# A change to a kernel

A Trainium2 kernel in raw Bass. Each change is traced through the code before it is run; then its result is given, and at the end why.

## The kernel

This version passes the check below. Lines that stand in the diff are not repeated here, as marked.

~~~python
from contextlib import ExitStack
import concourse.bass as bass
# ... lines 3 to 8 stand in the diff
AX = mybir.AxisListType
P = 128
B = 1024
T = B // P
S = 16
D = 16
Q = S * D
F = 39
K = 16
H = D
R = 8
GF = P // (2 * R)
G = -(-F // GF)
W = GF * R
HP = H // 2
# ... lines 24 to 64 stand in the diff
        def psum(name, shape, dt=F32):
            return ctx.enter_context(nc.psum_tensor(name, shape, dt))
# ... lines 67 to 76 stand in the diff
        alpha_r = sb("alpha_r", [P, 2, G, K])
        w_sb = sb("w_sb", [P, 2, H])
        hv_sb = sb("hv_sb", [P, 2])
        wbd = sb("wbd", [P, 2, H, K])
        a1_sb = sb("a1_sb", [W, 2, 2, P])
        a1t_sb = sb("a1t_sb", [P, 2, 2, P])
        coef = sb("coef", [P, G, HP, 2, K])
        w1_sb = sb("w1_sb", [P, 2, N1])
        w1d_sb = sb("w1d_sb", [DC, N1])
        w2_sb = sb("w2_sb", [P, M1, N2])
        w3_sb = sb("w3_sb", [P, M2])
# ... lines 88 to 97 stand in the diff
        z_sb = sb("z_sb", [P, 2, 2, P])
        h1_sb = sb("h1_sb", [P, M1, P])
        h2_sb = sb("h2_sb", [P, M2, P])
        y_sb = sb("y_sb", [P, T])
        xp = [psum(f"xp{i}", [P, HP, P]) for i in range(2)]
        ep = psum("ep", [P, 4, P])
# ... lines 104 to 121 stand in the diff
        a1_done = sem("a1_done")
        a1_copied = sem("a1_copied")
        a1t_done = sem("a1t_done")
# ... lines 125 to 134 stand in the diff
        z_done = sem("z_done")
        z_ready = sem("z_ready")
        h1_done = sem("h1_done")
        h1_ready = sem("h1_ready")
        h2_done = sem("h2_done")
        h2_ready = sem("h2_ready")
# ... lines 141 to 154 stand in the diff
            sp.dma_start(x0_sb[:, 2:T, :], x0_v[:, 2:T, :]).then_inc(s_x0[1], 16)
            sp.dma_start(w1_sb[:], w_top1_z.rearrange("(q p) n -> p q n", p=P)).then_inc(s_w1, 16)
            sp.dma_start(w1d_sb[:], w_top1_d).then_inc(s_w1, 16)
            sp.dma_start(dense_sb[:], dense_t).then_inc(s_w1, 16)
            sp.dma_start(b1_sb[:], b_top1).then_inc(s_w1, 16)
            sp.dma_start(w2_sb[:], w_top2.rearrange("(m p) n -> p m n", p=P)).then_inc(s_w2, 16)
            sp.dma_start(w3_sb[:], w_top3).then_inc(s_w2, 16)
            sp.dma_start(b2_sb[:], b_top2).then_inc(s_w2, 16)
            sp.wait_ge(y_ready, T)
            sp.dma_start(out.rearrange("(p t) o -> p (t o)", t=T), y_sb[:]).then_inc(s_out, 16)
# ... lines 165 to 241 stand in the diff
                                            coef[:, g, pair, :, :].rearrange("p h k -> p (h k)"),
# ... lines 243 to 265 stand in the diff
                                                start=(k == 0), stop=(k == M1 - 1))
                last.then_inc(h2_done, 1)
            def layer3(t):
                pe.wait_ge(h2_ready, t + 1)
                for k in range(M2):
# ... lines 271 to 303 stand in the diff
            steps = [0]
            def step(ins):
# ... lines 306 to 317 stand in the diff
                last = nc.vector.scalar_tensor_tensor(
                    out=wbd[:, dh, :, :], in0=w_sb[:, dh, :].unsqueeze(2).broadcast_to([P, H, K]),
# ... lines 320 to 337 stand in the diff
                s = (slot + g) % 2
# ... lines 339 to 351 stand in the diff
        def _(act):
# ... lines 353 to 360 stand in the diff
                for dh in range(2):
# ... lines 362 to 369 stand in the diff
                last.then_inc(coef_ready, 1)
            def repeat_x0(t, slot, gs):
                for g in gs:
                    if g == 0 and isinstance(t, int) and t < 3:
                        act.wait_ge(s_x0[min(t, 2) // 2], 16)
                    if g == 0 and not (isinstance(t, int) and t < 2):
                        act.wait_ge(xt_done, (t - 1) * G)
                    n = min(GF, F - g * GF)
                    src = x0_sb[:, bass.ds(t, 1), g * GF * H:(g * GF + n) * H]
# ... lines 379 to 405 stand in the diff
            def relu1(t):
                act.wait_ge(h1_done, t + 1)
                for m in range(M1):
                    last = nc.scalar.activation(h1_sb[:, m, :], hp1[:, m, :], ACT.Relu, bias=b1_sb[:, m:m + 1])
                last.then_inc(h1_ready, 1)
            def relu2(t):
                act.wait_ge(h2_done, t + 1)
                for m in range(M2):
                    last = nc.scalar.activation(h2_sb[:, m, :], h2_ps[:, m, :], ACT.Relu, bias=b2_sb[:, m:m + 1])
                last.then_inc(h2_ready, 1)
            def copy_y(t):
# ... lines 417 to 446 stand in the diff
            copy_y(T - 1)
def kernel(**inputs):
    import numpy as np
    import ml_dtypes
    import concourse.bacc as bacc
    from concourse.bass_utils import run_bass_kernel_spmd as run
    nc = bacc.Bacc("TRN2", target_bir_lowering=False, num_devices=1)
    arrays = {}
    def give(name, a):
        a = np.ascontiguousarray(a)
        arrays["in_" + name] = a
        return nc.dram_tensor("in_" + name, a.shape, mybir.dt.from_np(a.dtype), kind="ExternalInput").ap()
    dense = np.asarray(inputs["dense_ctx"])
    w_top1 = np.asarray(inputs["W_top1"])
    ids = give("ids", inputs["ids"])
    tables = [give(f"tbl_{f}", inputs[f"tbl_{f}"]) for f in range(S)]
    x0 = give("r_x0", inputs["r_x0"])
    w_top1_z = give("w_top1_z", w_top1[0:K * H].reshape(K, H, N1).transpose(1, 0, 2).reshape(K * H, N1))
    w_top1_d = give("w_top1_d", w_top1[K * H:])
    b_top1 = give("b_top1", np.asarray(inputs["b_top1"]).reshape(M1, P).T)
    w_top2 = give("w_top2", inputs["W_top2"])
    b_top2 = give("b_top2", np.asarray(inputs["b_top2"]).reshape(M2, P).T)
    w_top3 = give("w_top3", np.asarray(inputs["W_top3"]).reshape(M2, P).T)
    dense_t = give("dense_t", dense.reshape(P, T, DC).transpose(2, 1, 0).reshape(DC, B))
    w_dk = give("w_dk", np.asarray(inputs["L0_rec_w"]).transpose(2, 0, 1).reshape(D * K, H))
    hv_dk = give("hv_dk", np.asarray(inputs["L0_rec_hv"])[:, :, 0].T.reshape(2, P).T)
# ... lines 473 to 479 stand in the diff
    i = np.arange(GF)[None, None, None, :, None]
# ... lines 481 to 494 stand in the diff
~~~

## The check

Each version is built for the chip and then run in the instruction-level simulator with its race detector on. The run must end, and the outputs must be finite and agree with the reference within bounds. A version can fail by a data race, a semaphore race, a deadlock, NaN or inf, wrong values, a read of memory that it has not written, or a refusal by the build. The simulator fills memory that was never written with NaN and refuses most reads of bytes that still belong to an earlier tile.

## Change 1, to the kernel above

~~~diff
--- before.py
+++ after.py
@@ -3,6 +3,7 @@
 from concourse import mybir
 F32 = mybir.dt.float32
 BF16 = mybir.dt.bfloat16
+F16 = mybir.dt.float16
 I32 = mybir.dt.int32
 ALU = mybir.AluOpType
 ACT = mybir.ActivationFunctionType
@@ -24,41 +25,37 @@
 N1, N2 = 512, 256
 M1, M2 = N1 // P, N2 // P
 DC = 16
-EPAD = 272
-def windows():
+EPAD = Q + 2 * R
+GA = 3
+FIELDS_A = 10
+LP = 125
+LMAX = 10
+T2 = T // 2
+HB = T2 * P
+def window_grid():
     width = S * K
-    starts = []
-    for i in range(F):
-        first, last = width * i // F, (width * i + width - 1) // F
-        starts.append((max(0, last - R + 1), min(first, Q - R)))
-    return starts
-def window_runs():
-    bounds = windows()
-    runs, i = [], 0
-    while i < F:
-        best = (1, 1, bounds[i][0], 0)
-        for q0 in range(bounds[i][0], bounds[i][1] + 1):
-            for step in (6, 7):
-                n = 0
-                while i + n < F:
-                    q = q0 + 13 * (n // 2) + step * (n % 2)
-                    if not bounds[i + n][0] <= q <= bounds[i + n][1]:
-                        break
-                    n += 1
-                n -= n % 2
-                if n > best[0]:
-                    best = (n, n // 2, q0, step)
-        runs.append((i, best[1], best[2], best[3], best[0]))
-        i += best[0]
-    return runs
-def window_starts():
-    starts = []
-    for field, pairs, q0, step, n in window_runs():
-        starts += [q0 + 13 * (m // 2) + step * (m % 2) for m in range(n)]
-    return starts
+    grid = []
+    for g in range(G):
+        fields = range(g * GF, min((g + 1) * GF, F))
+        bounds = [(max(0, (width * i + width - 1) // F - R + 1), width * i // F) for i in fields]
+        fits = [(q0, step) for q0 in range(bounds[0][0], bounds[0][1] + 1) for step in (6, 7)
+                if all(lo <= q0 + 13 * (n // 2) + step * (n % 2) <= hi for n, (lo, hi) in enumerate(bounds))]
+        grid.append(fits[0])
+    return grid
+GRID = window_grid()
+assert GRID[GA][0] >= FIELDS_A * D - R and GRID[GA - 1][0] + 13 * 3 + 7 + R <= FIELDS_A * D
+def small_tables(rows):
+    return [(f, n // LP) for f, n in enumerate(rows) if n % LP == 0 and n <= LP * LMAX]
 def tower(nc, ids, tables, x0, w_top1_z, w_top1_d, b_top1, w_top2, b_top2, w_top3, dense_t,
-          w_dk, hv_dk, alpha, meets, consts, out):
-    runs = window_runs()
+          w_dk, hv_dk, alpha, meets, consts, small, out):
+    NS = len(small)
+    AT = [sum(j for f, j in small[:n]) for n in range(NS + 1)]
+    SLOTS = AT[NS]
+    large = [f for f in range(S) if f not in [f for f, j in small]]
+    large_a = [f for f in large if f < FIELDS_A]
+    large_b = [f for f in large if f >= FIELDS_A]
+    late = [[n for n in (2 * t, 2 * t + 1) if n < NS] for t in range(3)]
+    assert sum(len(n) for n in late) == NS
     with ExitStack() as ctx:
         def sb(name, shape, dt=F32):
             return ctx.enter_context(nc.sbuf_tensor(name, shape, dt))
@@ -67,10 +64,12 @@
         def sem(name):
             return ctx.enter_context(nc.semaphore(name))
         ids_sb = sb("ids_sb", [P, T, S], I32)
-        cst = sb("cst", [P, P + K + 2])
+        ids_f = sb("ids_f", [P, T, S])
+        cst = sb("cst", [P, P + K + 2 + SLOTS])
         ident = cst[:, 0:P]
         same_k = cst[:, P:P + K]
         of_h = cst[:, P + K:P + K + 2]
+        slot_row = cst[:, P + K + 2:]
         meets_sb = sb("meets_sb", [P, G, D, W], BF16)
         alpha_sb = sb("alpha_sb", [P, G, K])
         alpha3 = sb("alpha3", [P, G, 3, K], BF16)
@@ -88,10 +87,14 @@
         b1_sb = sb("b1_sb", [P, M1])
         b2_sb = sb("b2_sb", [P, M2])
         dense_sb = sb("dense_sb", [DC, B])
+        tab_sb = sb("tab_sb", [LP, SLOTS, D])
+        tab3 = sb("tab3", [LP, SLOTS, 3, D], BF16)
+        tab_r = sb("tab_r", [LP, SLOTS, D])
+        ids_bc = sb("ids_bc", [LP, NS, B], F16)
+        onehot = sb("onehot", [LP, SLOTS, HB], BF16)
         x0_sb = sb("x0_sb", [P, T, F * H])
         x_rep = sb("x_rep", [P, 2, G, H, GF, R])
-        e_sb = sb("e_sb", [P, 2, EPAD])
-        e_win = sb("e_win", [P, 2, G * W])
+        e_sb = sb("e_sb", [P, T, EPAD])
         e_both = sb("e_both", [P, 2, G, 2, W])
         et_sb = sb("et_sb", [P, 2, G, P])
         x_sb = sb("x_sb", [P, 2, HP, P])
@@ -104,18 +107,28 @@
         hp1 = psum("hp1", [P, M1, P])
         zp = psum("zp", [P, 4, P])
         mp = psum("mp", [P, 4, P])
-        e4_ps, y_ps, h2_ps = mp[:, 0, :], mp[:, 1, 0:1], mp[:, 2:4, :]
+        y_ps, h2_ps = ep[:, GA, 0:1], mp[:, 2:4, :]
         s_ids = sem("s_ids")
-        s_pad = sem("s_pad")
-        rep_pad = sem("rep_pad")
         s_cst = sem("s_cst")
         s_meets = sem("s_meets")
         s_alpha = sem("s_alpha")
         s_w = sem("s_w")
+        s_tab = sem("s_tab")
         s_w1 = sem("s_w1")
         s_w2 = sem("s_w2")
         s_x0 = [sem("s_x0_0"), sem("s_x0_1")]
-        s_e = [sem("s_e_0"), sem("s_e_1")]
+        s_ea = [sem("s_ea_0"), sem("s_ea_1")]
+        s_eb = [sem("s_eb_0"), sem("s_eb_1")]
+        e_pad = sem("e_pad")
+        rep_pad = sem("rep_pad")
+        ids_cast = sem("ids_cast")
+        bc_done = sem("bc_done")
+        bc_copied = sem("bc_copied")
+        tab_step = sem("tab_step")
+        tab_ready = sem("tab_ready")
+        oh_ready = sem("oh_ready")
+        oh_done = sem("oh_done")
+        oh_taken = sem("oh_taken")
         split_step = sem("split_step")
         alpha_split = sem("alpha_split")
         wbd_ready = sem("wbd_ready")
@@ -125,10 +138,12 @@
         a1t_copied = sem("a1t_copied")
         coef_done = sem("coef_done")
         coef_ready = sem("coef_ready")
-        act_step = sem("act_step")
-        win_ready = sem("win_ready")
-        et_done = sem("et_done")
-        et_ready = sem("et_ready")
+        wina_ready = sem("wina_ready")
+        winb_ready = sem("winb_ready")
+        eta_done = sem("eta_done")
+        etb_done = sem("etb_done")
+        eta_ready = sem("eta_ready")
+        etb_ready = sem("etb_ready")
         rep_ready = sem("rep_ready")
         xt_done = sem("xt_done")
         x_ready = sem("x_ready")
@@ -141,14 +156,24 @@
         y_done = sem("y_done")
         y_ready = sem("y_ready")
         s_out = sem("s_out")
-        def a1_bank(g, dh):
-            bank = xp[g % 2][0:W, 4 * dh:4 * dh + 4, :].rearrange("p c b -> p (c b)")
-            return bank[:, 0:8 * 3 * K].rearrange("p (d s k) -> p d s k", s=3, k=K)
+        def flat(bank):
+            return bank.rearrange("p a b -> p (a b)")
+        def a1_bank(dh):
+            return flat([zp, mp][dh][0:W])[:, 0:8 * 3 * K].rearrange("p (d s k) -> p d s k", s=3, k=K)
+        def bc_bank(half):
+            return xp[0][:, 4 * half:4 * half + 4, :]
+        def oh_bank(half, n):
+            bank = xp[1][:, 4 * (n % 2):4 * (n % 2) + 4, :] if half == 0 else hp1[:]
+            at = 0 if half == 0 else T2 * 3 * D * (n % 2)
+            return flat(bank)[:, at:at + T2 * 3 * D].rearrange("p (t s d) -> p t s d", s=3, d=D)
         block = ctx.enter_context(nc.Block())
         @block.sync
         def _(sp):
             sp.dma_start(ids_sb[:], ids.rearrange("(p t) f -> p t f", t=T)).then_inc(s_ids, 16)
             sp.dma_start(alpha_sb[:], alpha.rearrange("(g n) k -> n g k", n=P)).then_inc(s_alpha, 16)
+            for n, (f, j) in enumerate(small):
+                sp.dma_start(tab_sb[:, AT[n]:AT[n + 1], :],
+                             tables[f].rearrange("(p j) d -> p j d", j=j)).then_inc(s_tab, 16)
             sp.dma_start(meets_sb[:], meets).then_inc(s_meets, 16)
             x0_v = x0.rearrange("(p t) i h -> p t (i h)", t=T)
             sp.dma_start(x0_sb[:, 0:2, :], x0_v[:, 0:2, :]).then_inc(s_x0[0], 16)
@@ -165,77 +190,105 @@
             sp.wait_ge(s_out, 16)
         @block.gpsimd
         def _(pool):
-            nc.gpsimd.memset(e_win[:, :, F * R:], 0.0).then_inc(s_pad, 1)
+            nc.gpsimd.memset(e_sb[:, :, Q:], 0.0).then_inc(e_pad, 1)
             nc.gpsimd.memset(x_rep[:, :, G - 1, :, F - (G - 1) * GF:, :], 0.0).then_inc(rep_pad, 1)
             pool.wait_ge(s_ids, 16)
             for t in range(T):
-                if t >= 2:
-                    pool.wait_ge(win_ready, t - 1)
-                for f in range(S):
-                    pool.indirect_dma_start(e_sb[:, t % 2, f * D:(f + 1) * D], None, tables[f],
-                                            bass.IndirectOffsetOnAxis(ids_sb[:, t, f:f + 1], 0)).then_inc(s_e[t % 2], 16)
+                for s_e, fields in ((s_ea, large_a), (s_eb, large_b)):
+                    if t >= 2:
+                        pool.wait_ge(s_e[t % 2], 16 * len(fields) * (t // 2))
+                    for f in fields:
+                        pool.indirect_dma_start(e_sb[:, t, f * D:(f + 1) * D], None, tables[f],
+                                                bass.IndirectOffsetOnAxis(ids_sb[:, t, f:f + 1], 0))\
+                            .then_inc(s_e[t % 2], 16)
         @block.tensor
         def _(pe):
+            def spread_ids(n):
+                f = small[n][0]
+                for half in range(2):
+                    if n >= 1:
+                        pe.wait_ge(bc_copied, 2 * (n - 1) + half + 1)
+                    for c in range(T2):
+                        last = nc.tensor.transpose(bc_bank(half)[:, c, :],
+                                                   ids_f[:, T2 * half + c, f:f + 1].broadcast_to([P, P]), ident)
+                    last.then_inc(bc_done, 1)
+            def look_up(half, n):
+                pe.wait_ge(oh_ready, half * NS + n + 1)
+                if half == 0 and n >= 2:
+                    pe.wait_ge(oh_taken, n - 1)
+                for c in range(T2):
+                    for j in range(AT[n], AT[n + 1]):
+                        last = nc.tensor.matmul(oh_bank(half, n)[:, c, :, :], onehot[:, j, c * P:(c + 1) * P],
+                                                tab3[:, j, :, :], start=(j == AT[n]), stop=(j == AT[n + 1] - 1))
+                last.then_inc(oh_done, 1)
             def a1(g):
-                if g >= 2:
-                    pe.wait_ge(a1_copied, g - 1)
+                if g >= 1:
+                    pe.wait_ge(a1_copied, g)
                 for d in range(D):
-                    last = nc.tensor.matmul(a1_bank(g, d // 8)[:, d % 8, :, :], meets_sb[:, g, d, :],
+                    last = nc.tensor.matmul(a1_bank(d // 8)[:, d % 8, :, :], meets_sb[:, g, d, :],
                                             alpha3[:, g, :, :], start=True, stop=True)
                 last.then_inc(a1_done, 1)
-            def a1t_and_coef(g):
+            def a1_turn(g):
                 pe.wait_ge(a1_copied, g + 1)
                 if g >= 1:
                     pe.wait_ge(a1t_copied, g)
                 for dh in range(2):
                     last = nc.tensor.transpose(ep[:, dh, 0:W], a1_sb[:, g % 2, dh, :], ident[0:W, 0:W])
                 last.then_inc(a1t_done, 1)
+            def coefficients(g):
                 pe.wait_ge(a1t_copied, g + 1)
                 if g >= 1:
                     pe.wait_ge(coef_ready, g)
                 for dh in range(2):
-                    last = nc.tensor.matmul(hp1[:, 0:2, :].rearrange("p a b -> p (a b)"),
-                                            a1t_sb[:, g % 2, dh, :], wbd[:, dh, :, :],
+                    last = nc.tensor.matmul(flat(hp1[:, 0:2, :]), a1t_sb[:, g % 2, dh, :], wbd[:, dh, :, :],
                                             start=(dh == 0), stop=(dh == 1))
                 last.then_inc(coef_done, 1)
+            pe.wait_ge(s_cst, 16)
+            pe.wait_ge(ids_cast, 1)
+            spread_ids(0)
+            spread_ids(1)
             pe.wait_ge(s_meets, 16)
             pe.wait_ge(alpha_split, 1)
-            a1(0)
-            pe.wait_ge(s_cst, 16)
+            pe.wait_ge(tab_ready, 1)
             pe.wait_ge(wbd_ready, 1)
-            for g in range(G):
-                if g + 1 < G:
-                    a1(g + 1)
-                a1t_and_coef(g)
-            pe.wait_ge(a1_copied, G)
-            pe.wait_ge(coef_ready, G)
-            pe.wait_ge(s_w1, 64)
-            pe.wait_ge(s_w2, 48)
+            for n in range(max(NS, G + 1)):
+                if n < G:
+                    a1(n)
+                if n < NS:
+                    look_up(0, n)
+                if n < G:
+                    a1_turn(n)
+                if n + 2 < NS:
+                    spread_ids(n + 2)
+                if n < G:
+                    coefficients(n)
+            pe.wait_ge(bc_copied, 2 * NS)
+            pe.wait_ge(oh_taken, NS)
             def x0_turn(t, slot, g):
                 pe.wait_ge(rep_ready, t * G + g + 1)
                 if not (isinstance(t, int) and t == 0 and g < 2):
                     pe.wait_ge(x_ready, t * G + (g - 1))
-                if isinstance(t, int) and t == 0 and g < 2:
-                    pe.wait_ge(a1_copied, G)
                 for pair in range(HP):
                     last = nc.tensor.transpose(
                         xp[(slot + g) % 2][:, pair, :],
                         x_rep[:, slot, g, 2 * pair:2 * pair + 2, :, :].rearrange("p h i r -> p (h i r)"), ident)
                 last.then_inc(xt_done, 1)
-            def window_turn(t, slot):
-                pe.wait_ge(win_ready, t + 1)
-                if not (isinstance(t, int) and t == 0):
-                    pe.wait_ge(et_ready, 2 * t)
-                if not (isinstance(t, int) and t == 0):
-                    pe.wait_ge(z_ready, t)
-                for g in range(G):
-                    dst = ep[:, g, :] if g < 4 else e4_ps
-                    last = nc.tensor.transpose(dst, e_both[:, slot, g, :, :].rearrange("p h w -> p (h w)"), ident)
-                last.then_inc(et_done, 1)
+            def windows_a(t, slot):
+                pe.wait_ge(wina_ready, t + 1)
+                if not (isinstance(t, int) and t < 2):
+                    pe.wait_ge(y_ready, t - 1)
+                for g in range(GA):
+                    last = nc.tensor.transpose(ep[:, g, :], e_both[:, slot, g, :, :].rearrange("p h w -> p (h w)"),
+                                               ident)
+                last.then_inc(eta_done, 1)
+            def windows_b(t, slot):
+                pe.wait_ge(winb_ready, t + 1)
+                for g in range(GA, G):
+                    last = nc.tensor.transpose(mp[:, g - GA, :],
+                                               e_both[:, slot, g, :, :].rearrange("p h w -> p (h w)"), ident)
+                last.then_inc(etb_done, 1)
             def z_sum(t, slot, g):
                 pe.wait_ge(x_ready, t * G + g + 1)
-                if g == 0 and not (isinstance(t, int) and t == 0):
-                    pe.wait_ge(z_ready, t)
                 for pair in range(HP):
                     zh, c = pair // 4, pair % 4
                     last = nc.tensor.matmul(zp[32 * c:32 * c + 32, zh, :],
@@ -243,23 +296,19 @@
                                             x_sb[:, (slot + g) % 2, pair, :],
                                             start=(g == 0 and zh == 0), stop=(g == G - 1), skip_group_check=True)
                 last.then_inc(z_done, 1)
-            def layer1(t, slot, ms):
-                if 0 in ms:
-                    pe.wait_ge(z_ready, t + 1)
-                for m in ms:
+            def layer1(t, slot):
+                pe.wait_ge(z_ready, t + 1)
+                for m in range(M1):
                     cols = slice(m * P, (m + 1) * P)
                     nc.tensor.matmul(hp1[:, m, :], w1_sb[:, 0, cols], z_sb[:, slot, 0, :], start=True, stop=False)
                     nc.tensor.matmul(hp1[:, m, :], w1_sb[:, 1, cols], z_sb[:, slot, 1, :], start=False, stop=False)
                     last = nc.tensor.matmul(hp1[:, m, :], w1d_sb[:, cols], dense_sb[:, bass.ds(t * P, P)],
                                             start=False, stop=True)
-                if M1 - 1 in ms:
-                    last.then_inc(h1_done, 1)
-            def layer2(t):
+                last.then_inc(h1_done, 1)
+            def layer2(t, windows=True):
                 pe.wait_ge(h1_ready, t + 1)
-                if isinstance(t, int) and t == T - 1:
-                    pe.wait_ge(y_ready, t)
-                else:
-                    pe.wait_ge(et_ready, 2 * (t + 2))
+                if windows:
+                    pe.wait_ge(etb_ready, t + 2)
                 for m in range(M2):
                     for k in range(M1):
                         last = nc.tensor.matmul(h2_ps[:, m, :], w2_sb[:, k, m * P:(m + 1) * P], h1_sb[:, k, :],
@@ -271,33 +320,49 @@
                     last = nc.tensor.matmul(y_ps, h2_sb[:, k, :], w3_sb[:, k:k + 1],
                                             start=(k == 0), stop=(k == M2 - 1))
                 last.then_inc(y_done, 1)
-            def chunk(t, slot, first=False):
-                x0_turn(t, slot, 0)
-                x0_turn(t, slot, 1)
-                window_turn(t, slot)
+            def chunk(t, slot, first=False, last=False, looked_up=0):
+                windows_a(t, slot)
                 if not first:
-                    layer1(t - 1, 1 - slot, [0, 1])
+                    if looked_up:
+                        pe.wait_ge(oh_taken, looked_up)
+                    layer1(t - 1, 1 - slot)
+                windows_b(t, slot)
                 z_sum(t, slot, 0)
                 x0_turn(t, slot, 2)
-                if not first:
-                    layer1(t - 1, 1 - slot, [2, 3])
                 z_sum(t, slot, 1)
                 x0_turn(t, slot, 3)
                 z_sum(t, slot, 2)
                 x0_turn(t, slot, 4)
                 if not first:
                     layer2(t - 1)
+                if isinstance(t, int) and t < len(late):
+                    if first:
+                        pe.wait_ge(coef_ready, G)
+                    for n in late[t]:
+                        look_up(1, n)
                 z_sum(t, slot, 3)
+                if not last:
+                    x0_turn(t + 1, 1 - slot, 0)
                 z_sum(t, slot, 4)
+                if not last:
+                    x0_turn(t + 1, 1 - slot, 1)
                 if not first:
                     layer3(t - 1)
+            x0_turn(0, 0, 0)
+            x0_turn(0, 0, 1)
+            pe.wait_ge(coef_ready, G)
+            pe.wait_ge(s_w1, 64)
+            pe.wait_ge(s_w2, 48)
             chunk(0, 0, first=True)
-            with pe.Fori(0, T // 2 - 1) as i:
-                chunk(2 * i + 1, 1)
-                chunk(2 * i + 2, 0)
-            chunk(T - 1, 1)
-            layer1(T - 1, 1, [0, 1, 2, 3])
-            layer2(T - 1)
+            chunk(1, 1, looked_up=NS + sum(len(n) for n in late[:1]))
+            chunk(2, 0, looked_up=NS + sum(len(n) for n in late[:2]))
+            pe.wait_ge(oh_taken, 2 * NS)
+            with pe.Fori(0, 2) as i:
+                chunk(2 * i + 3, 1)
+                chunk(2 * i + 4, 0)
+            chunk(T - 1, 1, last=True)
+            layer1(T - 1, 1)
+            layer2(T - 1, windows=False)
             layer3(T - 1)
         @block.vector
         def _(dve):
@@ -306,12 +371,28 @@
                 steps[0] += 1
                 ins.then_inc(split_step, 1)
                 dve.wait_ge(split_step, steps[0])
+            def make_onehots(half, n):
+                if half == 0:
+                    dve.wait_ge(bc_copied, 2 * n + 1)
+                else:
+                    dve.wait_ge(oh_done, n + 1)
+                    dve.wait_ge(bc_copied, 2 * n + 2)
+                for j in range(AT[n], AT[n + 1]):
+                    last = nc.vector.tensor_scalar(onehot[:, j, :], ids_bc[:, n, half * HB:(half + 1) * HB],
+                                                   slot_row[0:LP, j:j + 1], None, ALU.is_equal)
+                last.then_inc(oh_ready, 1)
+            def take_rows(half, n):
+                dve.wait_ge(oh_done, half * NS + n + 1)
+                f = small[n][0]
+                nc.vector.tensor_reduce(e_sb[:, T2 * half:T2 * (half + 1), f * D:(f + 1) * D],
+                                        oh_bank(half, n).rearrange("p t s d -> p t d s"),
+                                        AX.X, ALU.add).then_inc(oh_taken, 1)
             dve.wait_ge(s_alpha, 16)
             step(nc.vector.tensor_copy(alpha3[:, :, 0, :], alpha_sb[:]))
             step(nc.vector.tensor_tensor(alpha_r[:, 0], alpha_sb[:], alpha3[:, :, 0, :], ALU.subtract))
             step(nc.vector.tensor_copy(alpha3[:, :, 1, :], alpha_r[:, 0]))
-            step(nc.vector.tensor_tensor(alpha_r[:, 1], alpha_r[:, 0], alpha3[:, :, 1, :], ALU.subtract))
-            nc.vector.tensor_copy(alpha3[:, :, 2, :], alpha_r[:, 1]).then_inc(alpha_split, 1)
+            nc.vector.tensor_tensor(alpha3[:, :, 2, :], alpha_r[:, 0], alpha3[:, :, 1, :], ALU.subtract)\
+              .then_inc(alpha_split, 1)
             dve.wait_ge(s_w, 32)
             dve.wait_ge(s_cst, 16)
             for dh in range(2):
@@ -320,18 +401,31 @@
                     scalar=hv_sb[:, dh:dh + 1], in1=same_k.unsqueeze(1).broadcast_to([P, H, K]),
                     op0=ALU.mult, op1=ALU.mult)
             last.then_inc(wbd_ready, 1)
-            for g in range(G):
-                dve.wait_ge(a1_done, g + 1)
-                if g >= 2:
-                    dve.wait_ge(a1t_done, g - 1)
-                for dh in range(2):
-                    last = nc.vector.tensor_reduce(
-                        a1_sb[:, g % 2, dh, :].rearrange("p (d k) -> p d k", k=K),
-                        a1_bank(g, dh).rearrange("p d s k -> p d k s"), AX.X, ALU.add)
-                last.then_inc(a1_copied, 1)
+            dve.wait_ge(tab_step, 1)
+            nc.vector.tensor_tensor(tab_r[:], tab_sb[:], tab3[:, :, 0, :], ALU.subtract).then_inc(tab_step, 1)
+            for n in range(max(NS, G)):
+                if n < NS:
+                    make_onehots(0, n)
+                if n == 0:
+                    dve.wait_ge(tab_step, 3)
+                    nc.vector.tensor_tensor(tab3[:, :, 2, :], tab_r[:], tab3[:, :, 1, :], ALU.subtract)\
+                      .then_inc(tab_ready, 1)
+                if n < G:
+                    dve.wait_ge(a1_done, n + 1)
+                    if n >= 2:
+                        dve.wait_ge(a1t_done, n - 1)
+                    for dh in range(2):
+                        last = nc.vector.tensor_reduce(
+                            a1_sb[:, n % 2, dh, :].rearrange("p (d k) -> p d k", k=K),
+                            a1_bank(dh).rearrange("p d s k -> p d k s"), AX.X, ALU.add)
+                    last.then_inc(a1_copied, 1)
+                if n < NS:
+                    take_rows(0, n)
             def products(t, slot, g, first=False):
                 if g == 0:
-                    dve.wait_ge(et_ready, 2 * (t + 1))
+                    dve.wait_ge(eta_ready, t + 1)
+                if g == GA:
+                    dve.wait_ge(etb_ready, t + 1)
                 dve.wait_ge(xt_done, t * G + g + 1)
                 if not (first and g < 2):
                     dve.wait_ge(z_done, t * G + (g - 1))
@@ -339,13 +433,20 @@
                 nc.vector.tensor_tensor(
                     x_sb[:, s, :, :], xp[s][:],
                     et_sb[:, slot, g, :].unsqueeze(1).broadcast_to([P, HP, P]), ALU.mult).then_inc(x_ready, 1)
-            for g in range(G):
-                products(0, 0, g, first=True)
-            with dve.Fori(0, T // 2 - 1) as i:
+            for t in range(3):
                 for g in range(G):
-                    products(2 * i + 1, 1, g)
+                    products(t, t % 2, g, first=(t == 0))
+                    if g % 2 == 0 and g // 2 < len(late[t]):
+                        make_onehots(1, late[t][g // 2])
+                    if g == 3:
+                        dve.wait_ge(oh_done, NS + late[t][-1] + 1)
+                        for n in late[t]:
+                            take_rows(1, n)
+            with dve.Fori(0, 2) as i:
                 for g in range(G):
-                    products(2 * i + 2, 0, g)
+                    products(2 * i + 3, 1, g)
+                for g in range(G):
+                    products(2 * i + 4, 0, g)
             for g in range(G):
                 products(T - 1, 1, g)
         @block.scalar
@@ -353,8 +454,12 @@
             act.dma_start(cst[:], consts).then_inc(s_cst, 16)
             act.dma_start(w_sb[:], w_dk.rearrange("(q p) h -> p q h", p=P)).then_inc(s_w, 16)
             act.dma_start(hv_sb[:], hv_dk).then_inc(s_w, 16)
-            act.wait_ge(s_cst, 16)
-            for g in range(G):
+            def copy_ids(n):
+                for half in range(2):
+                    act.wait_ge(bc_done, 2 * n + half + 1)
+                    nc.scalar.copy(ids_bc[:, n, half * HB:(half + 1) * HB],
+                                   flat(bc_bank(half)[0:LP])).then_inc(bc_copied, 1)
+            def copy_a1t(g):
                 act.wait_ge(a1t_done, g + 1)
                 if g >= 2:
                     act.wait_ge(coef_done, g - 1)
@@ -362,8 +467,9 @@
                     last = nc.scalar.copy(a1t_sb[:, g % 2, dh, :].rearrange("p (h w) -> p h w", h=2),
                                           ep[:, dh, 0:W].unsqueeze(1).broadcast_to([P, 2, W]))
                 last.then_inc(a1t_copied, 1)
+            def copy_coefficients(g):
                 act.wait_ge(coef_done, g + 1)
-                found = hp1[:, 0:2, :].rearrange("p a b -> p (a b)").rearrange("p (c h k) -> p c h k", h=2, k=K)
+                found = flat(hp1[:, 0:2, :]).rearrange("p (c h k) -> p c h k", h=2, k=K)
                 for h in range(2):
                     last = nc.scalar.activation(coef[:, g, :, h, :], found[:, :, h, :], ACT.Copy,
                                                 scale=of_h[:, h:h + 1])
@@ -379,27 +485,27 @@
                     nc.scalar.copy(x_rep[:, slot, g, :, 0:n, :],
                                    src.rearrange("p t (i h) -> p (t h) i", h=H).unsqueeze(3)
                                    .broadcast_to([P, H, n, R])).then_inc(rep_ready, 1)
-            def take_windows(t, slot, uses):
-                act.wait_ge(s_e[slot], 16 * S * (uses + 1))
-                if not (isinstance(t, int) and t < 2):
-                    act.wait_ge(et_done, t - 1)
-                for field, pairs, q0, stp, n in runs:
-                    base = e_sb[:, slot, q0:q0 + R]
-                    dst = e_win[:, slot, field * R:(field + n) * R]
-                    if n == 1:
-                        last = nc.scalar.copy(dst, base)
-                    else:
-                        src = bass.AP(tensor=base.tensor, offset=base.offset,
-                                      ap=[base.ap[0], [13, pairs], [stp, 2], [1, R]])
-                        last = nc.scalar.copy(dst.rearrange("p (j m r) -> p j m r", m=2, r=R), src)
-                last.then_inc(act_step, 1)
-                act.wait_ge(act_step, t + 1)
-                nc.scalar.copy(e_both[:, slot], e_win[:, slot, :].rearrange("p (g w) -> p g w", w=W)
-                               .unsqueeze(2).broadcast_to([P, G, 2, W])).then_inc(win_ready, 1)
-            def copy_windows(t, slot):
-                act.wait_ge(et_done, t + 1)
-                nc.scalar.copy(et_sb[:, slot, 0:4, :], ep[:]).then_inc(et_ready, 1)
-                nc.scalar.copy(et_sb[:, slot, G - 1, :], mp[:, 0, :]).then_inc(et_ready, 1)
+            def take_windows(t, slot, gs):
+                for g in gs:
+                    q0, stp = GRID[g]
+                    base = e_sb[:, bass.ds(t, 1), q0:q0 + R]
+                    src = bass.AP(tensor=base.tensor, offset=base.offset,
+                                  ap=[base.ap[0], [0, 2], [13, GF // 2], [stp, 2], [1, R]])
+                    last = nc.scalar.copy(e_both[:, slot, g, :, :].rearrange("p h (j m r) -> p h j m r", m=2, r=R),
+                                          src)
+                return last
+            def windows_a(t, slot, uses):
+                act.wait_ge(s_ea[slot], 16 * len(large_a) * (uses + 1))
+                take_windows(t, slot, range(GA)).then_inc(wina_ready, 1)
+            def windows_b(t, slot, uses):
+                act.wait_ge(s_eb[slot], 16 * len(large_b) * (uses + 1))
+                take_windows(t, slot, range(GA, G)).then_inc(winb_ready, 1)
+            def copy_a(t, slot):
+                act.wait_ge(eta_done, t + 1)
+                nc.scalar.copy(et_sb[:, slot, 0:GA, :], ep[:, 0:GA, :]).then_inc(eta_ready, 1)
+            def copy_b(t, slot):
+                act.wait_ge(etb_done, t + 1)
+                nc.scalar.copy(et_sb[:, slot, GA:G, :], mp[:, 0:G - GA, :]).then_inc(etb_ready, 1)
             def copy_z(t, slot):
                 act.wait_ge(z_done, (t + 1) * G)
                 nc.scalar.copy(z_sb[:, slot, :, :], zp[:, 0:2, :]).then_inc(z_ready, 1)
@@ -417,30 +523,53 @@
                 act.wait_ge(y_done, t + 1)
                 nc.scalar.copy(y_sb[:, bass.ds(t, 1)], y_ps).then_inc(y_ready, 1)
             def chunk(t, slot, uses, first=False, last=False):
-                copy_windows(t, slot)
+                copy_a(t, slot)
+                windows_b(t, slot, uses)
+                copy_b(t, slot)
                 if not last:
                     repeat_x0(t + 1, 1 - slot, [0, 1])
                 if not first:
                     relu1(t - 1)
                 if not last:
-                    repeat_x0(t + 1, 1 - slot, [2, 3, 4])
+                    repeat_x0(t + 1, 1 - slot, [2, 3])
                 if not first:
                     relu2(t - 1)
                 if not last:
-                    take_windows(t + 1, 1 - slot, uses + slot)
+                    repeat_x0(t + 1, 1 - slot, [4])
+                    windows_a(t + 1, 1 - slot, uses + slot)
+                copy_z(t, slot)
                 if not first:
                     copy_y(t - 1)
-                copy_z(t, slot)
+            act.wait_ge(s_ids, 16)
+            nc.scalar.copy(ids_f[:], ids_sb[:]).then_inc(ids_cast, 1)
+            act.wait_ge(s_tab, 16 * NS)
+            nc.scalar.copy(tab3[:, :, 0, :], tab_sb[:]).then_inc(tab_step, 1)
+            copy_ids(0)
+            act.wait_ge(tab_step, 2)
+            nc.scalar.copy(tab3[:, :, 1, :], tab_r[:]).then_inc(tab_step, 1)
+            copy_ids(1)
+            act.wait_ge(rep_pad, 1)
+            act.wait_ge(s_cst, 16)
+            for n in range(max(NS, G)):
+                if n < G:
+                    copy_a1t(n)
+                    repeat_x0(0, 0, [n])
+                if n + 2 < NS:
+                    copy_ids(n + 2)
+                if n < G:
+                    copy_coefficients(n)
             act.wait_ge(s_w1, 64)
             act.wait_ge(s_w2, 48)
-            act.wait_ge(s_pad, 1)
-            act.wait_ge(rep_pad, 1)
-            repeat_x0(0, 0, range(G))
-            take_windows(0, 0, 0)
+            act.wait_ge(e_pad, 1)
+            act.wait_ge(oh_taken, NS)
+            windows_a(0, 0, 0)
             chunk(0, 0, 0, first=True)
-            with act.Fori(0, T // 2 - 1) as i:
-                chunk(2 * i + 1, 1, i)
-                chunk(2 * i + 2, 0, i + 1)
+            chunk(1, 1, 0)
+            chunk(2, 0, 1)
+            act.wait_ge(oh_taken, 2 * NS)
+            with act.Fori(0, 2) as i:
+                chunk(2 * i + 3, 1, i + 1)
+                chunk(2 * i + 4, 0, i + 2)
             chunk(T - 1, 1, T // 2 - 1, last=True)
             relu1(T - 1)
             relu2(T - 1)
@@ -473,7 +602,8 @@
     alpha_rows = np.zeros((G * P, K), np.float32)
     alpha_rows[0:S * F] = np.asarray(inputs["L0_rec_alpha"])
     alpha = give("alpha", alpha_rows)
-    starts = np.array(window_starts())
+    small = small_tables([inputs[f"tbl_{f}"].shape[0] for f in range(S)])
+    starts = np.array([q0 + 13 * (m // 2) + step * (m % 2) for q0, step in GRID for m in range(GF)])
     n = np.arange(P)[:, None, None, None, None]
     g = np.arange(G)[None, :, None, None, None]
     d = np.arange(D)[None, None, :, None, None]
@@ -481,14 +611,15 @@
     r = np.arange(R)[None, None, None, None, :]
     field = g * GF + i
     flat = D * (g * P + n) + d
-    meet = (n // S == i) & (field < F) & (flat // F == starts[np.minimum(field, F - 1)] + r)
+    meet = (n // S == i) & (field < F) & (flat // F == starts[field] + r)
     meets = give("meets", meet.reshape(P, G, D, W).astype(ml_dtypes.bfloat16))
     p = np.arange(P)[:, None]
     of_h = p // W == np.arange(2)[None, :]
+    rows = [p * j + np.arange(j)[None, :] for f, j in small]
     consts = give("consts", np.concatenate(
-        [np.eye(P), p % K == np.arange(K)[None, :], of_h], axis=1).astype(np.float32))
+        [np.eye(P), p % K == np.arange(K)[None, :], of_h] + rows, axis=1).astype(np.float32))
     out = nc.dram_tensor("out_y", (B, 1), F32, kind="ExternalOutput").ap()
     tower(nc, ids, tables, x0, w_top1_z, w_top1_d, b_top1, w_top2, b_top2, w_top3, dense_t,
-          w_dk, hv_dk, alpha, meets, consts, out)
+          w_dk, hv_dk, alpha, meets, consts, small, out)
     result = run(nc, [arrays], core_ids=[0])
     return result.results[0]["out_y"]
~~~

### Trace

1. The hunks in diff order.
 - Header: adds F16, GA=3, LP=125, T2=4, HB=512, `GRID`, `small_tables`.
 - Buffers: adds `ids_f`, a wider `cst`, `tab_sb`, `tab3`, `tab_r`, `ids_bc`, `onehot`, `e_sb[P,T,EPAD]`. Drops `e_win`. `y_ps` moves to `ep`.
 - Semaphores: the window and gather semaphores split into a and b parts; new `tab_step`, `bc_*`, `oh_*`.
 - PSUM views: `a1_bank` on zp/mp, `bc_bank` on xp[0], `oh_bank` on xp[1] or hp1.
 - Sync: table loads on `s_tab`. Pool: gathers for large fields only.
 - PE, DVE, ACT: a new setup pipeline and reordered chunks.
 - Host: `starts`, `small`, extra `consts` columns.

2. Does `GRID` satisfy its asserts? g=0: field 0 is bounded to [0,0] and field 1 to 6, giving (0,6); fields 2 to 7 take 13,19,26,32,39,45, all allowed. g=1 is (52,7), since field 15 needs 98=52+39+7. g=2: field 16 allows [104,105] and field 17 needs 111, so (104,7), ending at 158 ≤ 160. g=3: 157 is forced and field 31 needs 203, so (157,7) ≥ 152. g=4: (209,7) ends at 248 for field 38. Slot 39 starts at 255 and reads to column 262. Columns from 256 are zeroed under `e_pad`, and `field < F` zeroes its coefficients. `starts` has 40 entries, so `starts[field]` stays in range.

3. Is the lookup right? A row is `p*j + jj` both in `"(p j) d -> p j d"` and in `rows`. Ids are at most 1249, exact in fp16. The transpose of a column broadcast gives out[m,p]=ids[p] on every m; `ids_bc` column c*128+p matches `onehot[:, j, c*P:(c+1)*P]`. The matmul is 125x128 by 125x48 in bf16. The three bf16 parts are summed over s by `take_rows`, innermost after `p t d s`. The output [P,4,16] fits `e_sb`.

4. Is the table split ordered? ACT takes `tab_step` to 1, DVE waits 1 and takes it to 2, ACT waits 2 and takes it to 3, DVE waits 3. Each increment follows from the last, so no wait has a second way to be met. The alpha split keeps three waited steps, and the fourth instruction reads parts already waited for.

5. PSUM totals: xp 2x2 banks plus ep, hp1, zp, mp make 8. `a1_bank` uses 384 columns of one bank. `oh_bank(0,n)` alternates xp[1] banks behind `oh_taken >= n-1`. On hp1 it uses columns 0:192 and 192:384 of one bank; does DVE read there during PE writes? DVE waits `oh_done` for `late[t][-1]` before either `take_rows`, so both lookups have finished. Each c group stops before the next start, so clearing bits harms nothing. `late[t][-1]` needs NS of 5 or 6; the table sizes are not printed.

6. Setup deadlock? PE runs spread 0, then spread 1 behind `bc_copied` 1 and 2. ACT copies ids 0 before waiting for `tab_step` 2, which DVE supplies after wbd without needing PE. DVE `make_onehots(0,0)` needs `bc_copied` 1, then `tab_step` 3 gives `tab_ready`. Trip 0 on PE: a1(0), look_up, a1_turn(0) behind `a1_copied` 1, spread 2 behind `bc_copied` 3 and 4, coefficients behind `a1t_copied` 1. ACT goes copy_a1t(0), repeat_x0, copy_ids(2), copy_coefficients(0), the same order. Trip 2 needs `oh_taken` 1, given in DVE trip 0. After the loop `bc_copied 2*NS` and `oh_taken NS` free xp for x0_turn(0).

7. ep in the main loop. `windows_a(t)` waits `y_ready >= t-1`, the copy of y(t-2), the last y written. `wina_ready >= t+1` comes after copy_a(t-1) on ACT, whose queue the Trainium skill (PSUM page) calls strict FIFO. layer3(t-1) waits `h2_ready >= t`, issued after copy_a(t), so ACT is not reading ep. At the tail, `h2_ready` 8 follows copy_y(6).

8. mp, zp and hp1. `windows_b(t)` waits winb t+1, after relu2(t-2) and copy_b(t-1). layer2(t-1) waits `etb_ready >= t+1`, so copy_b(t) is done. The removed `z_ready` wait before z_sum(t,0): layer1(t-1) waits `z_ready >= t` earlier in the chunk. layer1 on hp1 waits `oh_taken` at NS+2, then NS+4, then 2*NS. Half-1 lookups follow layer2(t-1), which waited `h1_ready >= t`; chunk 0 uses `coef_ready` G.

9. xp parity. x0_turn(t+1,1-slot,0) goes to xp[1-slot], last used by (t,g=3), and waits `x_ready >= tG+4`. g=1 waits (t+1)G. Both are exact. For DVE at t=0, `make_onehots` follow products 0 and 2; product 3 needs only x0_turn 3 and z_sum 1, which PE issues before the lookups. PE then finds `oh_ready`, so no cycle arises.

10. Gather counts. Pool waits `16*len*(t//2)` before reusing a parity semaphore. ACT uses are 0,0,1,1,2,2,3,3 for t=0..7 (chunk(2,0,1) passes 1 to t=3; loop i=1 passes 3 to t=7). `windows_b` also reads field 9 from column 157, covered by the earlier `s_ea` wait. Half-1 rows are first read by windows_a(4), after `oh_taken >= 2*NS`. DVE writes t=4..7 while ACT reads t≤3, which are disjoint.

11. Buffer reuse. e_both slots follow `eta_done`/`etb_done` waits on ACT. et_sb reuse follows copy_z(t-2), whose z_done implies the products. `onehot` half 1 waits `oh_done n+1`. x_rep reuse waits `xt_done (t-1)*G`.

12. Space: roughly 144.7 KB without slots at NS=6, plus about 1252 bytes per slot. It fits up to about 54 slots against 208 KiB; the slot count is not printed.

13. Operand form in `take_windows`: four free pairs `[0,2],[13,4],[stp,2],[1,8]` on ACT. Is that too many? The SBUF page of the Trainium skill describes operands with a 4-D layout of step/count pairs beside a separate channel count, which allows four; it does not state ACTIVATE's own limit. `base.offset` now also carries a register-dependent t inside the loop. If the dynamic part were not in `offset`, the windows taken inside the loop would be wrong; the printed lines copy the full offset and show no loss.

14. Weighing: no ordering or value fault was found. The riskiest new access is the hp1 sharing between lookups and layer1, closed by `pe.wait_ge(oh_taken, looked_up)`. What remains is the four-pair ACT operand and its dynamic offset, then unseen table sizes. The forecast is a pass.

Verdict before the run: it passes the check (chance of passing: 75 in 100).

### Result

The version passed the check.

## Why change 1 passed

A near version failed with a data race:

~~~text
PsumBankConflict: PSUM bank conflict (core 0): DVE READ(hp1) and the earlier PE WRITE(hp1) both use PSUM bank 5, partitions 0-31, and nothing orders them: the earlier instruction is PE instruction #499 and engine DVE is only synchronized with PE instructions through #473.
Prior Instruction I-899 :  PE Matmult out=[dt.float32@hp1_set+336:[[512, 128], [1, 48]]] in=[dt.bfloat16@tab3_set+528:[[2592, 125], [1, 48]], dt.bfloat16@onehot_set+6016:[[27648, 125], [1, 128]]] start_tensor_calc=False stop_tensor_calc=False tile_size=(128, 128) tile_position=(0, 0) 
[cut]
~~~

From that version to this one:

~~~diff
--- before.py
+++ after.py
@@ -440,4 +440,5 @@
                         make_onehots(1, late[t][g // 2])
                     if g == 3:
+                        dve.wait_ge(oh_done, NS + late[t][-1] + 1)
                         for n in late[t]:
                             take_rows(1, n)
~~~

The easiest place to break was `hp1`. For half 1, `oh_bank` gives both lookups of a pair the same bank: `at` is `T2 * 3 * D * (n % 2)`, so even n takes columns 0:192 and odd n takes 192:384. PE issues both back to back in `for n in late[t]`. `take_rows(1, n)` itself waits only for its own `oh_done`, so the first read could begin while PE fills the other columns. `dve.wait_ge(oh_done, NS + late[t][-1] + 1)` holds DVE until both have finished.

The near version lacks exactly that line. Its message names a DVE read and a PE matmul in PSUM bank 5. The write `hp1_set+336` is 192 + 3*48: an odd n, c = 3. `tab3_set+528` is slot 11, and `onehot_set+6016` is 11*512 + 384, the same slot and c. So the pair is likely the read of the even n against the lookup of the odd n. The columns differ, yet the conflict stands.

The rule is both the message's and the PSUM page's: two engines must be kept apart by bank and quadrant, not by address. The added wait makes no cycle: PE reaches both lookups without needing anything DVE does after `products` at g = 3, apart from `make_onehots`, which come earlier.

On a chip. No chip run of this version is shown, and a pass in the simulator leaves that open.

The trace in hindsight. The forecast was right. Step 5 decided it: it asked whether DVE reads the `hp1` bank during PE writes and closed this on `late[t][-1]`, the very wait the near version lacks. Step 14 instead named `pe.wait_ge(oh_taken, looked_up)`, which guards layer 1's later writes, not the pair.

Step 2 is false in "ends at 248 for field 38": that window starts at 248 (209 + 39) and covers columns 248 to 255. Step 9 is false in "product 3 needs only x0_turn 3 and z_sum 1": at `g == GA` DVE also waits for `etb_ready`. This is harmless, because PE issues `windows_b` before `z_sum(t, slot, 0)` and ACT's `copy_b` needs only that.

The pass settles step 13 for build and simulator. Step 12's unprinted slot count can now be formed: 2592/48 = 54 slots, so 144,560 + 54*1252 = 212,168 bytes with NS = 6, under about 212,800; NS itself is still not printed. Step 5 rested on NS being 5 or 6.

To carry over. When two accumulation results share a PSUM bank in disjoint columns, check that the reader of the first also waits for the writes of the second, or that those writes wait for the read, because the bank and quadrant conflict, not the columns.
